# A change to a kernel

A Trainium2 kernel in Tile for eight cores. Each change is traced through the code before it is run; then its result is given, and at the end why.

## The inputs

From the reference program:

~~~python
kernel_name = 'mk_conv_attn_hybrid_d2_conv_nhwc96_b0d37e'
~~~

The reference program's inputs, by name, type and shape, before any split over the cores:

~~~text
x: bfloat16 [4, 64, 64, 96]
L0_conv_ln_gamma: bfloat16 [96]
L0_conv_ln_beta: bfloat16 [96]
L0_conv_W_in: bfloat16 [96, 4896]
L0_conv_b_in: bfloat16 [4896]
L0_conv_W_out: bfloat16 [96, 96]
L0_conv_b_out: bfloat16 [96]
L1_attn_Wqkv: bfloat16 [96, 288]
L1_attn_bqkv: bfloat16 [288]
L1_attn_Wff: bfloat16 [96, 96]
L1_attn_bff: bfloat16 [96]
L1_ffn_W1: bfloat16 [384, 96]
L1_ffn_b1: bfloat16 [384]
L1_ffn_W2: bfloat16 [96, 384]
L1_ffn_b2: bfloat16 [96]
~~~

## The kernel

This version passes the check below. Lines that stand in the diff are not repeated here, as marked.

~~~python
import numpy as np
import ml_dtypes
import concourse.bass as bass
from concourse import mybir
from concourse.libnrt import get_dma_mask_from_physical, logical_to_physical_core_id
from concourse.libnrt import PhysicalAddress
BF = mybir.dt.bfloat16
F32 = mybir.dt.float32
F16 = mybir.dt.float16
U16 = mybir.dt.uint16
AL = mybir.AluOpType
AF = mybir.ActivationFunctionType
ET = mybir.EngineType
C = 96
H = 48
T = 4096
CH = 512
NCH = T // CH
NG = 4
GRP = 512
MAGIC = float(3 * 2 ** 30)
def input_shard_spec():
    return {"x": (("core_a", "core_b"), None, None, None)}
def _tables():
    bf = np.zeros((128, 128 + 144 + 96 + 96 + 64 + 96 + 64 * 12), np.float32)
    off = {}
    pos = 0
    def put(name, arr):
        nonlocal pos
        off[name] = (pos, arr.shape[0], arr.shape[1])
        bf[: arr.shape[0], pos:pos + arr.shape[1]] = arr
        pos += arr.shape[1]
    put("ident", np.eye(128, dtype=np.float32))
    ind = np.zeros((128, 144), np.float32)
    for cg in range(3):
        for p in range(128):
            ind[p, cg * 48 + cg * 16 + p // 8] = 1.0
    put("ind", ind)
    j = -1.0 / 96.0
    jhi = float(np.float32(j).astype(ml_dtypes.bfloat16))
    put("jhi", np.full((96, 96), jhi, np.float32))
    put("jlo", np.full((96, 96), j - jhi, np.float32))
    oh = np.zeros((96, 64), np.float32)
    for k in range(8):
        oh[:, k * 8 + k] = 1.0
    put("oh", oh)
    hm = np.zeros((96, 96), np.float32)
    for h in range(6):
        hm[h * 16:(h + 1) * 16, h * 16:(h + 1) * 16] = 0.25
    put("hm", hm)
    sel = np.zeros((8, 8 * 96), np.float32)
    for k in range(8):
        sel[k, k * 96:(k + 1) * 96] = 1.0
    put("sel", sel)
    f = np.zeros((96, 288), np.float32)
# ... lines 56 to 62 stand in the diff
    nc = tc.nc
    out = outs[0]
    x = ins["x"]
    tab, off, ftab = _tables()
    tab_d = nc.inline_tensor(tab, name="tab_bf")
    ftab_d = nc.inline_tensor(ftab, name="tab_f32")
    W_in, b_in = ins["L0_conv_W_in"], ins["L0_conv_b_in"]
# ... lines 70 to 101 stand in the diff
    for i, eng in enumerate((nc.sync, nc.scalar, nc.sync, nc.scalar)):
        eng.dma_start(out=xt[:, 2 * i:2 * i + 2], in_=xv[:, 2 * i:2 * i + 2])
    tabs = cp.tile([128, tab.shape[1]], BF, name="tabs")
    nc.gpsimd.dma_start(out=tabs[:], in_=tab_d[:, :])
    ftabs = cp.tile([C, 288], F32, name="ftabs")
    nc.gpsimd.dma_start(out=ftabs[:], in_=ftab_d[:, :])
    def K(name):
        o, r, n = off[name]
        return tabs[0:r, o:o + n]
    ident = K("ident")
# ... lines 112 to 126 stand in the diff
    betab = cp.tile([C, 1], BF, name="betab")
    nc.scalar.dma_start(out=betab[:], in_=ins["L0_conv_ln_beta"].rearrange("(n o) -> n o", o=1))
    Wo = cp.tile([H, 2, C], BF, name="Wo")
    nc.sync.dma_start(out=Wo[:, 0, :], in_=ins["L0_conv_W_out"][bass.ds(hb_sp * H, H), :])
# ... lines 131 to 210 stand in the diff
            nc.vector.tensor_copy(z[:, m * CH:(m + 1) * CH], zp[:])
            sq = wp.tile([C, CH], BF, name="sq")
            nc.scalar.activation(sq[:], zp[:], AF.Square)
# ... lines 214 to 309 stand in the diff
            nc.sync.dma_start(out=ubc[:, cg, :],
                              in_=du[H + cg * 16:H + (cg + 1) * 16, c0 + 1:c0 + 1 + CH].rearrange("(a o) t -> a o t", o=1).to_broadcast([16, 8, CH]))
        yp = ytile([H, CH], "yp")
        for cg in range(3):
            def proj(base, name):
                p = big(name)
# ... lines 316 to 329 stand in the diff
            for sh in range(2):
                init = 0.0 if m == 0 else prev[cg][:, sh, CH - 1:CH]
                nc.vector.tensor_tensor_scan(g[:, sh, :], ap_[:, sh, :], bp_[:, sh, :], init, AL.mult, AL.add)
            prev[cg] = g
            cgp = wp.tile([128, 2, CH], BF, name="cgp")
            eng = nc.gpsimd if (m * 3 + cg) % 2 == 0 else nc.vector
            eng.tensor_tensor(cgp[:], c_s[:], g[:], AL.mult)
# ... lines 337 to 408 stand in the diff
        y1 = wp.tile([128, 4, C], F16, name="y1")
# ... lines 410 to 421 stand in the diff
            if r == 0:
                cnt = 0
                for s in range(1, 8):
                    ps = logical_to_physical_core_id(arm.logical + s, arm.node_id_4)
                    cnt += bin(get_dma_mask_from_physical(ps, arm.pa.phys)).count("1")
                cc.wait_inc(sem, cnt, acquire=[gath[:]])
                for s in range(8):
                    src = fin[:] if s == 0 else gath[:, s, grp, :]
                    for kk in range(2):
                        nc.gpsimd.dma_start(out=ov[s // 2, 2 * grp + kk, s % 2],
                                            in_=src[kk * 64:(kk + 1) * 64, :])
            else:
                pa, mask = peer(arm, 0)
                cc.remote_dma(gath[:, r, grp, :], fin[:], remote_sem=sem,
                              pid=pa.pnc, routing_id=pa.rid, dma_engine_mask=mask)
~~~

## The check

Each version is built for the chip and then run in the instruction-level simulator with its race detector on. The run must end, and the outputs must be finite and agree with the reference within bounds. A version can fail by a data race, a semaphore race, a deadlock, NaN or inf, wrong values, a read of memory that it has not written, or a refusal by the build. The simulator fills memory that was never written with NaN and refuses most reads of bytes that still belong to an earlier tile. Tile gives a tile its slot at its first write; tiles of one tag take their slots in the order in which the code first writes them, while other ready work may be reordered; a deadlock over slots is found when the kernel is built. The race detector takes semaphore waits and drains, with what follows from them, as order. Queue order serves between TensorE's matmuls and transposes, except in the row-tile case below; on another engine it does not order a compute instruction's write after an earlier compute instruction's read, whatever the distance. It also counts as data races, when nothing orders them, two engines on one PSUM bank and 32-partition quadrant, reads included; two matmuls from different row tiles of one tiling mode into one bank and quadrant; and two Pool instructions in which different Q7 cores both read or both write the same 16 partitions, the cores being counted from each operand's start partition. A wait on an engine's compute instruction covers its earlier compute instructions. Most reads of SBUF or PSUM bytes last written under another tensor's name are refused, padding included.

## Change 1, to the kernel above

~~~diff
--- before.py
+++ after.py
@@ -56,7 +56,7 @@
     f[:, 0:96] = np.eye(96) - 1.0 / 96.0
     for c in range(96):
         g = c // 3
-        f[g * 3:(g + 1) * 3, 96 + c] = 1.0 / (3.0 * T)
+        f[g * 3:(g + 1) * 3, 96 + c] = 1.0 / 3.0
     f[:, 192:288] = np.eye(96)
     return bf.astype(ml_dtypes.bfloat16), off, f
 def kernel(tc, ins, outs):
@@ -70,32 +70,24 @@
     with (
         tc.sbuf_pool(name="const", bufs=1) as cp,
         tc.sbuf_pool(name="work", bufs=2) as wp,
-        tc.psum_pool(name="psb", bufs=2) as psb,
-        tc.psum_pool(name="psm", bufs=1) as psm,
     ):
-        def big(name):
-            return psb.tile([128, 2, 512], F32, name=name, tag="big")
-        def misc(shape, dt, name):
-            return psm.tile(shape, dt, name=name, tag="misc", bufs=2)
-        def ytile(shape, name):
-            return psm.tile(shape, F32, name=name, tag="y", bufs=1)
         yo = cp.tile([H, NG * GRP], BF, name="yo")
         s1o = cp.tile([C, C], BF, name="s1o")
         gath = cp.tile([128, 8, NG, 384], BF, name="gath")
         with tc.collective(
             replica_groups=[list(range(8))],
             shared_outs=[yo[:], s1o[:], gath[:]],
-            sems=9,
+            sems=6 + NG,
         ) as cc:
             body(nc, tc, cc, ins, out, x, tab, off, tab_d, ftab_d, W_in, b_in,
-                 cp, wp, psb, psm, big, misc, ytile, yo, s1o, gath)
+                 cp, wp, yo, s1o, gath)
 def peer(arm, rank):
     logical = arm.logical - arm.logical % 8 + rank
     phys = logical_to_physical_core_id(logical, arm.node_id_4)
     pa = PhysicalAddress.from_phys(phys, node_id=arm.node_id_4)
     return pa, get_dma_mask_from_physical(arm.pa.phys, phys)
 def body(nc, tc, cc, ins, out, x, tab, off, tab_d, ftab_d, W_in, b_in,
-         cp, wp, psb, psm, big, misc, ytile, yo, s1o, gath):
+         cp, wp, yo, s1o, gath):
     nc.scalar.preload_act_table_set("natural_log_exp_and_others")
     xt = cp.tile([128, 8, 4, C], BF, name="xt")
     xv = x.rearrange("b h w c -> (b h w) c").rearrange("(m p j) c -> p m j c", p=128, j=4)
@@ -112,15 +104,19 @@
     i96 = ident[0:C, 0:C]
     hb_sp = nc.sync.partition_id() % 2
     hb_pe = nc.tensor.partition_id() % 2
-    NW = 2 * H + H + 3 * 768
+    NW = 3 * H + 3 * 768
     W = cp.tile([C + 1, NW], BF, name="W")
     b_in2 = b_in.rearrange("(o n) -> o n", o=1)
-    spans = [(2 * C, H, 0, 48), (0, H, H, 48), (C, H, 2 * H, 48),
-             (3 * C, 768, 3 * H, 768), (3 * C + 1536, 768, 3 * H + 768, 768),
-             (3 * C + 3072, 768, 3 * H + 1536, 768)]
-    for base, n, dst, step in spans:
-        nc.sync.dma_start(out=W[0:C, dst:dst + n], in_=W_in[:, bass.ds(hb_sp * step + base, n)])
-        nc.sync.dma_start(out=W[C:C + 1, dst:dst + n], in_=b_in2[:, bass.ds(hb_sp * step + base, n)])
+    big_in = W_in[:, 3 * C:].rearrange("c (k n) -> c k n", k=3)
+    big_b = b_in2[:, 3 * C:].rearrange("c (k n) -> c k n", k=3)
+    for base, dst in ((2 * C, 0), (0, H)):
+        nc.sync.dma_start(out=W[0:C, dst:dst + H], in_=W_in[:, bass.ds(hb_sp * H + base, H)])
+        nc.sync.dma_start(out=W[C:C + 1, dst:dst + H], in_=b_in2[:, bass.ds(hb_sp * H + base, H)])
+    Wv = W[:, 3 * H:].rearrange("c (k n) -> c k n", k=3)
+    nc.sync.dma_start(out=Wv[0:C], in_=big_in[:, :, bass.ds(hb_sp * 768, 768)])
+    nc.sync.dma_start(out=Wv[C:C + 1], in_=big_b[:, :, bass.ds(hb_sp * 768, 768)])
+    nc.sync.dma_start(out=W[0:C, 2 * H:3 * H], in_=W_in[:, bass.ds(hb_sp * H + C, H)])
+    nc.sync.dma_start(out=W[C:C + 1, 2 * H:3 * H], in_=b_in2[:, bass.ds(hb_sp * H + C, H)])
     AO, BO, CO = 3 * H, 3 * H + 768, 3 * H + 1536
     gam8 = cp.tile([8, C], BF, name="gam8")
     nc.scalar.dma_start(out=gam8[:], in_=ins["L0_conv_ln_gamma"].rearrange("(o n) -> o n", o=1).to_broadcast([8, C]))
@@ -131,80 +127,120 @@
     nc.sync.dma_start(out=Wo[:, 1, :], in_=ins["L0_conv_W_out"][bass.ds(H - hb_sp * H, H), :])
     Ib = cp.tile([C + 1, C], BF, name="Ib")
     nc.vector.tensor_copy(Ib[0:C, :], i96)
-    nc.scalar.dma_start(out=Ib[C:C + 1, :], in_=ins["L0_conv_b_out"].rearrange("(o n) -> o n", o=1))
+    nc.gpsimd.dma_start(out=Ib[C:C + 1, :], in_=ins["L0_conv_b_out"].rearrange("(o n) -> o n", o=1))
     Wqkv = cp.tile([C + 1, 288], BF, name="Wqkv")
-    nc.scalar.dma_start(out=Wqkv[0:C, :], in_=ins["L1_attn_Wqkv"][:, :])
-    nc.scalar.dma_start(out=Wqkv[C:C + 1, :], in_=ins["L1_attn_bqkv"].rearrange("(o n) -> o n", o=1))
+    nc.gpsimd.dma_start(out=Wqkv[0:C, :], in_=ins["L1_attn_Wqkv"][:, :])
+    nc.gpsimd.dma_start(out=Wqkv[C:C + 1, :], in_=ins["L1_attn_bqkv"].rearrange("(o n) -> o n", o=1))
     Wff = cp.tile([C, C], BF, name="Wff")
-    nc.scalar.dma_start(out=Wff[:], in_=ins["L1_attn_Wff"][:, :])
+    nc.gpsimd.dma_start(out=Wff[:], in_=ins["L1_attn_Wff"][:, :])
     bff = cp.tile([1, C], BF, name="bff")
-    nc.scalar.dma_start(out=bff[:], in_=ins["L1_attn_bff"].rearrange("(o n) -> o n", o=1))
+    nc.gpsimd.dma_start(out=bff[:], in_=ins["L1_attn_bff"].rearrange("(o n) -> o n", o=1))
     w1 = cp.tile([128, 3, C], BF, name="w1")
-    nc.scalar.dma_start(out=w1[:], in_=ins["L1_ffn_W1"].rearrange("(b p) c -> p b c", p=128))
+    nc.gpsimd.dma_start(out=w1[:], in_=ins["L1_ffn_W1"].rearrange("(b p) c -> p b c", p=128))
     w2 = cp.tile([C, 384], BF, name="w2")
-    nc.scalar.dma_start(out=w2[:], in_=ins["L1_ffn_W2"][:, :])
+    nc.gpsimd.dma_start(out=w2[:], in_=ins["L1_ffn_W2"][:, :])
     b1 = cp.tile([128, 3, 1], BF, name="b1")
-    nc.scalar.dma_start(out=b1[:], in_=ins["L1_ffn_b1"].rearrange("(b p o) -> p b o", p=128, o=1))
+    nc.gpsimd.dma_start(out=b1[:], in_=ins["L1_ffn_b1"].rearrange("(b p o) -> p b o", p=128, o=1))
     b2 = cp.tile([128, C], BF, name="b2")
-    nc.scalar.dma_start(out=b2[:], in_=ins["L1_ffn_b2"].rearrange("(o n) -> o n", o=1).to_broadcast([128, C]))
-    eps = cp.tile([128, 3], F32, name="eps")
+    nc.gpsimd.dma_start(out=b2[:], in_=ins["L1_ffn_b2"].rearrange("(o n) -> o n", o=1).to_broadcast([128, C]))
+    eps = cp.tile([128, 2], F32, name="eps")
     nc.vector.memset(eps[:, 0:1], 1e-5)
     nc.vector.memset(eps[:, 1:2], 1e-3)
-    nc.vector.memset(eps[:, 2:3], 0.0)
     ones = cp.tile([128, 128], BF, name="ones")
     nc.vector.memset(ones[:], 1.0)
+    onef = cp.tile([1, C], F32, name="onef")
+    nc.vector.memset(onef[:], 1.0)
     xT = cp.tile([C + 1, T], BF, name="xT")
-    xn = cp.tile([C + 1, T], BF, name="xn")
+    xn = cp.tile([C + 1, T], F16, name="xn")
     ua = cp.tile([C + 1, NG * GRP], BF, name="ua")
     nc.gpsimd.memset(xT[C:C + 1, :], 1.0)
     nc.gpsimd.memset(xn[C:C + 1, :], 1.0)
     nc.gpsimd.memset(ua[C:C + 1, :], 1.0)
+    du = cp.tile([C, T + 1], F16, name="du")
+    nc.vector.memset(du[:, 0:1], 0.0)
+    gd = cp.tile([H, T], F16, name="gd")
+    ysb = cp.tile([H, 2, NG * GRP], BF, name="ysb")
+    tsb = cp.tile([C, NG * GRP], BF, name="tsb")
+    M = cp.tile([C + 1, C], BF, name="M")
+    W1T = cp.tile([C, 3, 128], F16, name="W1T")
+    W2T = cp.tile([128, 3, C], F16, name="W2T")
+    b1f = cp.tile([128, 3], F32, name="b1f")
+    b2h = cp.tile([128, C], F16, name="b2h")
+    WqT = cp.tile([C, C + 1], BF, name="WqT")
+    s1 = cp.tile([C, C], BF, name="s1")
+    n1 = cp.tile([C, C], BF, name="n1")
+    e97 = cp.tile([1, C + 1], BF, name="e97")
+    nc.vector.memset(e97[:], 0.0)
+    nc.vector.memset(e97[:, C:C + 1], 1.0)
     def q_mul(ap16):
         u = ap16.bitcast(U16)
         nc.vector.tensor_scalar(u, u, MAGIC, MAGIC, AL.add, AL.subtract)
-    G = misc([C, C], F32, "G")
-    S = ytile([C, 1], "S")
+    def norm(src, dst, n, alloc, evac):
+        zc = alloc([C, n], "zc")
+        nc.tensor.matmul(zc[:], i96, src, start=True, stop=False)
+        nc.tensor.matmul(zc[:], K("jhi"), src, start=False, stop=False)
+        nc.tensor.matmul(zc[:], K("jlo"), src, start=False, stop=True)
+        sq = wp.tile([C, n], BF, name="sq2")
+        nc.scalar.activation(sq[:], zc[:], AF.Square)
+        zs = wp.tile([C, n], BF, name="zs")
+        evac(zs[:], zc[:])
+        vs = alloc([1, n], "vv")
+        nc.tensor.matmul(vs[:], ones[0:C, 0:1], sq[:], start=True, stop=True)
+        lv = wp.tile([1, n], F32, name="lv2")
+        nc.scalar.activation(lv[:], vs[:], AF.Ln, bias=eps[0:1, 0:1], scale=1.0 / 96.0)
+        rf = wp.tile([1, n], F32, name="rf2")
+        nc.scalar.activation(rf[:], lv[:], AF.Exp, scale=-0.5)
+        rb = alloc([C, n], "rb")
+        nc.tensor.matmul(rb[:], onef[:], rf[:], start=True, stop=True)
+        nc.vector.tensor_tensor(dst, zs[:], rb[:], AL.mult)
+    with (
+        tc.psum_pool(name="psb", bufs=2) as psb,
+        tc.psum_pool(name="psm", bufs=1) as psm,
+    ):
+        scan_phase(**{k: v for k, v in locals().items()})
+    with tc.psum_pool(name="pst", bufs=1) as pst:
+        tail_phase(**{k: v for k, v in locals().items() if k not in ("psb", "psm")})
+def scan_phase(nc, tc, cc, ins, cp, wp, psb, psm, yo, s1o, xt, K, ident, i96, hb_pe, W, AO, BO, CO,
+               gam8, betab, Wo, Ib, Wqkv, Wff, bff, w1, w2, b1, b2, eps, ones, xT, xn, ua, du, gd, ysb, tsb,
+               M, W1T, W2T, b1f, b2h, WqT, s1, n1, e97, q_mul, norm, ftabs, **_):
+    def big(name):
+        return psb.tile([128, 2, CH], F32, name=name, tag="big")
+    def misc(shape, dt, name):
+        return psm.tile(shape, dt, name=name, tag="misc", bufs=2)
+    def ytile(shape, name):
+        return psm.tile(shape, F32, name=name, tag="y", bufs=1)
+    bst = cp.tile([C, 8, 6], F32, name="bst")
     for m in range(8):
+        tp = psb.tile([C, 4, 128], BF, name="tp", tag="big") if m % 2 else misc([C, 4, 128], BF, "tp")
         for j in range(4):
-            t = xt[:, m, j, :]
-            nc.tensor.matmul(G[:], t, t, start=(m + j == 0), stop=(m == 7 and j == 3))
-            nc.tensor.matmul(S[:], t, ones[:, 0:1], start=(m + j == 0), stop=(m == 7 and j == 3))
+            nc.tensor.transpose(tp[:, j, :], xt[:, m, j, :], ident)
+        nc.vector.bn_stats(bst[:, m, :], tp[:].rearrange("c j p -> c (j p)"))
+        nc.scalar.copy(xT[0:C, m * CH:(m + 1) * CH].rearrange("c (p j) -> c j p", j=4), tp[:])
     st = cp.tile([C, 8], F32, name="st")
-    gd_ = cp.tile([C, C], F32, name="gdiag")
-    nc.vector.scalar_tensor_tensor(gd_[:], G[:], 1.0, ftabs[:, 192:288], AL.mult, AL.mult, accum_out=st[:, 0:1])
-    nc.vector.tensor_copy(st[:, 1:2], S[:])
+    nc.vector.bn_aggr(st[:, 0:2], bst[:].rearrange("c a b -> c (a b)"))
+    nc.vector.scalar_tensor_tensor(st[:, 1:2], st[:, 0:1], st[:, 0:1], st[:, 1:2], AL.mult, AL.add)
     gs = misc([C, 2], F32, "gs")
     nc.tensor.matmul(gs[:], ftabs[:, 96:192], st[:, 0:2], start=True, stop=True)
     nc.vector.tensor_copy(st[:, 2:4], gs[:])
-    nc.vector.tensor_tensor(st[:, 4:5], st[:, 3:4], st[:, 3:4], AL.mult)
-    nc.vector.tensor_tensor(st[:, 4:5], st[:, 2:3], st[:, 4:5], AL.subtract)
-    nc.scalar.activation(st[:, 5:6], st[:, 4:5], AF.Ln, bias=eps[0:C, 0:1])
+    nc.vector.scalar_tensor_tensor(st[:, 4:5], st[:, 2:3], st[:, 2:3], st[:, 3:4], AL.mult, AL.subtract)
+    nc.scalar.activation(st[:, 5:6], st[:, 4:5], AF.Ln, bias=eps[0:C, 0:1], scale=-1.0)
     nc.scalar.activation(st[:, 6:7], st[:, 5:6], AF.Exp, scale=-0.5)
-    nc.vector.scalar_tensor_tensor(st[:, 7:8], st[:, 3:4], -1.0, st[:, 6:7], AL.mult, AL.mult)
-    W1 = cp.tile([C + 1, C], BF, name="Wcen")
+    W1 = cp.tile([C + 1, C], F16, name="Wcen")
     nc.vector.tensor_scalar(W1[0:C, :], ftabs[:, 0:96], st[:, 6:7], None, AL.mult)
+    nc.vector.scalar_tensor_tensor(st[:, 7:8], st[:, 2:3], -1.0, st[:, 6:7], AL.mult, AL.mult)
     po = misc([1, C], F32, "po")
     nc.tensor.matmul(po[:], st[:, 7:8], ftabs[:, 0:96], start=True, stop=True)
     nc.vector.tensor_copy(W1[C:C + 1, :], po[:])
-    for m in range(8):
-        tp = misc([C, 4, 128], BF, "tp")
-        for j in range(4):
-            nc.tensor.transpose(tp[:, j, :], xt[:, m, j, :], ident)
-        dst = xT[0:C, m * CH:(m + 1) * CH].rearrange("c (p j) -> c j p", j=4)
-        if m % 2 == 0:
-            nc.vector.tensor_copy(dst, tp[:])
-        else:
-            nc.scalar.copy(dst, tp[:])
-    selg = cp.tile([8, 8, C], BF, name="selg")
+    selg = cp.tile([8, 8, C], F16, name="selg")
     nc.vector.tensor_tensor(selg[:], K("sel").rearrange("p (a b) -> p a b", a=8),
                             gam8[:, None, :].to_broadcast([8, 8, C]), AL.mult)
     betaf = cp.tile([C, 1], F32, name="betaf")
     nc.vector.tensor_copy(betaf[:], betab[:])
-    z = cp.tile([C, T], BF, name="z")
+    z = cp.tile([C, T], F16, name="z")
     oh = K("oh").rearrange("p (a b) -> p a b", a=8)
-    for grp in ((0, 2), (2, 8)):
-        lo, hi = grp
-        vs = ytile([8, CH], "vs")
+    last_exp = [None]
+    def layer_norm(lo, hi):
+        vs = psm.tile([8, CH], F32, name="vs", tag="kv", bufs=1)
         for m in range(lo, hi):
             zp = misc([C, CH], F32, "zp")
             nc.tensor.matmul(zp[:], W1[:], xT[:, m * CH:(m + 1) * CH], start=True, stop=True)
@@ -214,96 +250,62 @@
             nc.tensor.matmul(vs[:], oh[:, m, :], sq[:], start=(m == lo), stop=(m == hi - 1))
         lv = wp.tile([8, CH], F32, name="lv", bufs=1)
         nc.scalar.activation(lv[:], vs[:], AF.Ln, bias=eps[0:8, 1:2], scale=1.0 / 96.0)
-        rf = wp.tile([8, CH], F32, name="rf", bufs=1)
-        nc.scalar.activation(rf[:], lv[:], AF.Exp, scale=-0.5)
-        rh = wp.tile([8, 2, CH], BF, name="rh", bufs=1)
-        nc.vector.tensor_copy(rh[:, 0, :], rf[:])
-        nc.vector.tensor_tensor(rh[:, 1, :], rf[:], rh[:, 0, :], AL.subtract)
+        rf = wp.tile([8, CH], F16, name="rf", bufs=1)
+        last_exp[0] = nc.scalar.activation(rf[:], lv[:], AF.Exp, scale=-0.5)
         for m in range(lo, hi):
             rb = misc([C, CH], F32, "rb")
-            nc.tensor.matmul(rb[:], selg[:, m, :], rh[:, 0, :], start=True, stop=False)
-            nc.tensor.matmul(rb[:], selg[:, m, :], rh[:, 1, :], start=False, stop=True)
+            nc.tensor.matmul(rb[:], selg[:, m, :], rf[:], start=True, stop=True)
             sl = slice(m * CH, (m + 1) * CH)
             nc.vector.tensor_tensor(xn[0:C, sl], z[:, sl], rb[:], AL.mult)
             nc.vector.tensor_scalar(xn[0:C, sl], xn[0:C, sl], betaf[:], None, AL.add)
-    du = cp.tile([C, T + 1], BF, name="du")
-    nc.vector.memset(du[:, 0:1], 0.0)
-    gd = cp.tile([H, T], BF, name="gd")
-    for m in range(8):
-        sl = slice(m * CH, (m + 1) * CH)
-        dup = misc([C, CH], F32, "dup")
-        nc.tensor.matmul(dup[:], W[:, 0:C], xn[:, sl], start=True, stop=True)
-        nc.scalar.copy(du[:, m * CH + 1:(m + 1) * CH + 1], dup[:])
-    for m in range(8):
-        sl = slice(m * CH, (m + 1) * CH)
-        gp = misc([H, CH], F32, "gp")
-        nc.tensor.matmul(gp[:], W[:, C:C + H], xn[:, sl], start=True, stop=True)
-        gsb = wp.tile([H, CH], BF, name="gsb")
-        nc.scalar.activation(gsb[:], gp[:], AF.Sigmoid)
-        nc.gpsimd.tensor_tensor(gd[:, sl], gsb[:], du[0:H, m * CH + 1:(m + 1) * CH + 1], AL.mult)
-    w1h = cp.tile([128, 3, C], F16, name="w1h")
-    nc.vector.tensor_copy(w1h[:], w1[:])
-    q_mul(w1h[:])
-    w1b = cp.tile([128, 3, C], BF, name="w1b")
-    nc.vector.tensor_copy(w1b[:], w1h[:])
-    W1T = cp.tile([C, 3, 128], F16, name="W1T")
-    w2h = cp.tile([C, 384], F16, name="w2h")
-    nc.vector.tensor_copy(w2h[:], w2[:])
-    q_mul(w2h[:])
-    w2b = cp.tile([C, 384], BF, name="w2b")
-    nc.vector.tensor_copy(w2b[:], w2h[:])
-    W2T = cp.tile([128, 3, C], F16, name="W2T")
-    for b in range(3):
-        tp = misc([C, 128], BF, "tw1")
-        nc.tensor.transpose(tp[:], w1b[:, b, :], ident)
-        nc.vector.tensor_copy(W1T[:, b, :], tp[:])
-        tp2 = misc([128, C], BF, "tw2")
-        nc.tensor.transpose(tp2[:], w2b[:, b * 128:(b + 1) * 128], i96)
-        nc.vector.tensor_copy(W2T[:, b, :], tp2[:])
-    b1h = cp.tile([128, 3], F16, name="b1h")
-    nc.vector.tensor_copy(b1h[:], b1[:, :, 0])
-    q_mul(b1h[:])
-    b1f = cp.tile([128, 3], F32, name="b1f")
-    nc.vector.tensor_copy(b1f[:], b1h[:])
-    b2h = cp.tile([128, C], F16, name="b2h")
-    nc.vector.tensor_copy(b2h[:], b2[:])
-    q_mul(b2h[:])
-    WqT = cp.tile([C, C + 1], BF, name="WqT")
-    tq = misc([C, C + 1], BF, "tq")
-    nc.tensor.transpose(tq[:], Wqkv[:, 0:C], ident[0:C + 1, 0:C + 1])
-    nc.vector.tensor_copy(WqT[:], tq[:])
-    ysb = cp.tile([H, 2, NG * GRP], BF, name="ysb")
-    tsb = cp.tile([C, NG * GRP], BF, name="tsb")
-    kvp = psm.tile([C, C], F32, name="kvp", tag="kv", bufs=1)
+            dup = misc([C, CH], F32, "dup")
+            nc.tensor.matmul(dup[:], W[:, 0:C], xn[:, sl], start=True, stop=True)
+            nc.scalar.copy(du[:, m * CH + 1:(m + 1) * CH + 1], dup[:])
+    def gates():
+        for m in range(8):
+            sl = slice(m * CH, (m + 1) * CH)
+            gp = misc([H, CH], F32, "gp")
+            nc.tensor.matmul(gp[:], W[:, C:C + H], xn[:, sl], start=True, stop=True)
+            gsb = wp.tile([H, CH], F16, name="gsb")
+            sg = nc.scalar.activation(gsb[:], gp[:], AF.Sigmoid)
+            tc.add_manual_dep(sg.ins, last_exp[0].ins.name,
+                              mybir.DependencyInfo(mybir.DependencyClass.NoSync, mybir.DependencyReason.DATA),
+                              reason="one activation table switch")
+            nc.vector.tensor_tensor(gd[:, sl], gsb[:], du[0:H, m * CH + 1:(m + 1) * CH + 1], AL.mult)
+    def post_weights():
+        w1h = cp.tile([128, 3, C], F16, name="w1h")
+        nc.vector.tensor_copy(w1h[:], w1[:])
+        q_mul(w1h[:])
+        w1b = cp.tile([128, 3, C], BF, name="w1b")
+        nc.vector.tensor_copy(w1b[:], w1h[:])
+        w2h = cp.tile([C, 384], F16, name="w2h")
+        nc.vector.tensor_copy(w2h[:], w2[:])
+        q_mul(w2h[:])
+        w2b = cp.tile([C, 384], BF, name="w2b")
+        nc.vector.tensor_copy(w2b[:], w2h[:])
+        for b in range(3):
+            tp = misc([C, 128], BF, "tw1")
+            nc.tensor.transpose(tp[:], w1b[:, b, :], ident)
+            nc.vector.tensor_copy(W1T[:, b, :], tp[:])
+            tp2 = misc([128, C], BF, "tw2")
+            nc.tensor.transpose(tp2[:], w2b[:, b * 128:(b + 1) * 128], i96)
+            nc.vector.tensor_copy(W2T[:, b, :], tp2[:])
+        b1h = cp.tile([128, 3], F16, name="b1h")
+        nc.vector.tensor_copy(b1h[:], b1[:, :, 0])
+        q_mul(b1h[:])
+        nc.vector.tensor_copy(b1f[:], b1h[:])
+        nc.vector.tensor_copy(b2h[:], b2[:])
+        q_mul(b2h[:])
+        tq = misc([C, C + 1], BF, "tq")
+        nc.tensor.transpose(tq[:], Wqkv[:, 0:C], ident[0:C + 1, 0:C + 1])
+        nc.vector.tensor_copy(WqT[:], tq[:])
     ind = K("ind").rearrange("p (a b) -> p a b", a=3)
     prev = [None, None, None]
     xTv = xT[:].rearrange("c (k h w) -> c k h w", h=2, w=256)
-    def norm(src, dst, name):
-        zc = misc([C, GRP], F32, "zc" + name)
-        nc.tensor.matmul(zc[:], i96, src, start=True, stop=False)
-        nc.tensor.matmul(zc[:], K("jhi"), src, start=False, stop=False)
-        nc.tensor.matmul(zc[:], K("jlo"), src, start=False, stop=True)
-        sq = wp.tile([C, GRP], BF, name="sq2")
-        nc.scalar.activation(sq[:], zc[:], AF.Square)
-        zs = wp.tile([C, GRP], BF, name="zs")
-        nc.vector.tensor_copy(zs[:], zc[:])
-        vs = misc([1, GRP], F32, "vv" + name)
-        nc.tensor.matmul(vs[:], ones[0:C, 0:1], sq[:], start=True, stop=True)
-        lv = wp.tile([1, GRP], F32, name="lv2")
-        nc.scalar.activation(lv[:], vs[:], AF.Ln, bias=eps[0:1, 0:1], scale=1.0 / 96.0)
-        rf = wp.tile([1, GRP], F32, name="rf2")
-        nc.scalar.activation(rf[:], lv[:], AF.Exp, scale=-0.5)
-        rh = wp.tile([1, 2, GRP], BF, name="rh2")
-        nc.vector.tensor_copy(rh[:, 0, :], rf[:])
-        nc.vector.tensor_tensor(rh[:, 1, :], rf[:], rh[:, 0, :], AL.subtract)
-        rb = misc([C, GRP], F32, "rb" + name)
-        nc.tensor.matmul(rb[:], ones[0:1, 0:C], rh[:, 0, :], start=True, stop=False)
-        nc.tensor.matmul(rb[:], ones[0:1, 0:C], rh[:, 1, :], start=False, stop=True)
-        nc.vector.tensor_tensor(dst, zs[:], rb[:], AL.mult)
-    for m in range(NCH):
+    def chunk(m):
         c0 = m * CH
-        dbc = wp.tile([128, 3, CH], BF, name="dbc")
-        ubc = wp.tile([128, 3, CH], BF, name="ubc")
+        dbc = wp.tile([128, 3, CH], F16, name="dbc")
+        ubc = wp.tile([128, 3, CH], F16, name="ubc")
         for cg in range(3):
             nc.sync.dma_start(out=dbc[:, cg, :],
                               in_=du[cg * 16:(cg + 1) * 16, c0:c0 + CH].rearrange("(a o) t -> a o t", o=1).to_broadcast([16, 8, CH]))
@@ -316,14 +318,14 @@
                 for sh in range(2):
                     o = base + cg * 256 + sh
                     nc.tensor.matmul(p[:, sh, :], W[:, o:o + 255:2], xn[:, c0:c0 + CH], start=True, stop=True)
-                sb = wp.tile([128, 2, CH], BF, name=name + "s")
+                sb = wp.tile([128, 2, CH], F16, name=name + "s")
                 nc.scalar.copy(sb[:], p[:])
                 return sb
             a_s = proj(AO, "pa")
             b_s = proj(BO, "pb")
-            ap_ = wp.tile([128, 2, CH], BF, name="ap_")
+            ap_ = wp.tile([128, 2, CH], F16, name="ap_")
             nc.vector.tensor_tensor(ap_[:], a_s[:], dbc[:, cg:cg + 1, :].to_broadcast([128, 2, CH]), AL.mult)
-            bp_ = wp.tile([128, 2, CH], BF, name="bp_")
+            bp_ = wp.tile([128, 2, CH], F16, name="bp_")
             nc.gpsimd.tensor_tensor(bp_[:], b_s[:], ubc[:, cg:cg + 1, :].to_broadcast([128, 2, CH]), AL.mult)
             c_s = proj(CO, "pc")
             g = wp.tile([128, 2, CH], BF, name="g%d" % cg)
@@ -337,72 +339,95 @@
             for sh in range(2):
                 nc.tensor.matmul(yp[:], ind[:, cg, :], cgp[:, sh, :],
                                  start=(cg == 0 and sh == 0), stop=(cg == 2 and sh == 1))
+        return yp
+    def finish(m, yp):
+        c0 = m * CH
         nc.vector.tensor_tensor(ysb[:, :, m * 256:(m + 1) * 256],
                                 yp[:].rearrange("c (h w) -> c h w", h=2),
                                 gd[:, c0:c0 + CH].rearrange("c (h w) -> c h w", h=2), AL.mult)
-        if m % 2 == 1:
-            grp = m // 2
-            gs_ = slice(grp * GRP, (grp + 1) * GRP)
-            for arm in tc.SwitchCoreId([ET.Pool], n=128):
-                r = arm.logical % 8
-                pa, mask = peer(arm, r ^ 1)
-                cc.remote_dma(yo[:, gs_], ysb[:, 1 - r % 2, gs_], remote_sem=cc.sems[grp],
-                              pid=pa.pnc, routing_id=pa.rid, dma_engine_mask=mask)
-            cc.wait_inc(cc.sems[grp], 16, acquire=[yo[:, gs_]])
-            tp = misc([C, GRP], F32, "tps")
-            nc.tensor.matmul(tp[:], Ib[:], xTv[:, 2 * grp:2 * grp + 2, bass.ds(hb_pe, 1), :], start=True, stop=False)
-            nc.tensor.matmul(tp[:], Wo[:, 0, :], ysb[:, bass.ds(hb_pe, 1), gs_], start=False, stop=False)
-            nc.tensor.matmul(tp[:], Wo[:, 1, :], yo[:, gs_], start=False, stop=True)
-            nc.scalar.copy(tsb[:, gs_], tp[:])
-            norm(tsb[:, gs_], ua[0:C, gs_], "a")
-            kvt = big("kvt")
-            for s in range(4):
-                nc.tensor.matmul(kvt[:, s // 2, (s % 2) * 192:(s % 2) * 192 + 192],
-                                 ua[:, grp * GRP + s * 128:grp * GRP + (s + 1) * 128], Wqkv[:, C:3 * C], start=True, stop=True)
-            kvs = wp.tile([128, 2, 384], BF, name="kvs")
-            nc.scalar.copy(kvs[:], kvt[:, :, 0:384])
-            for s in range(4):
-                kk = kvs[:, s // 2, (s % 2) * 192:(s % 2) * 192 + 96]
-                vv = kvs[:, s // 2, (s % 2) * 192 + 96:(s % 2) * 192 + 192]
-                nc.tensor.matmul(kvp[:], vv, kk, start=(grp == 0 and s == 0), stop=(grp == 3 and s == 3))
-    s1 = cp.tile([C, C], BF, name="s1")
+    def send(idx, k0, k1):
+        cs = slice(k0 * 256, k1 * 256)
+        for arm in tc.SwitchCoreId([ET.Pool], n=128):
+            r = arm.logical % 8
+            pa, mask = peer(arm, r ^ 1)
+            cc.remote_dma(yo[:, cs], ysb[:, 1 - r % 2, cs], remote_sem=cc.sems[idx],
+                          pid=pa.pnc, routing_id=pa.rid, dma_engine_mask=mask)
+        cc.wait_inc(cc.sems[idx], 16, acquire=[yo[:, cs]])
+    def post(k0, k1):
+        n = (k1 - k0) * 256
+        cs = slice(k0 * 256, k1 * 256)
+        tp = misc([C, n], F32, "tps")
+        nc.tensor.matmul(tp[:], Ib[:], xTv[:, k0:k1, bass.ds(hb_pe, 1), :], start=True, stop=False)
+        nc.tensor.matmul(tp[:], Wo[:, 0, :], ysb[:, bass.ds(hb_pe, 1), cs], start=False, stop=False)
+        nc.tensor.matmul(tp[:], Wo[:, 1, :], yo[:, cs], start=False, stop=True)
+        nc.scalar.copy(tsb[:, cs], tp[:])
+        norm(tsb[:, cs], ua[0:C, cs], n, lambda sh, nm: misc(sh, F32, nm), nc.vector.tensor_copy)
+        kvt = big("kvt")
+        nt = n // 128
+        for s in range(nt):
+            nc.tensor.matmul(kvt[:, s // 2, (s % 2) * 192:(s % 2) * 192 + 192],
+                             ua[:, k0 * 256 + s * 128:k0 * 256 + (s + 1) * 128], Wqkv[:, C:3 * C], start=True, stop=True)
+        kvs = wp.tile([128, 2, 384], BF, name="kvs")
+        nc.scalar.copy(kvs[:, 0:nt // 2, :], kvt[:, 0:nt // 2, 0:384])
+        for s in range(nt):
+            kk = kvs[:, s // 2, (s % 2) * 192:(s % 2) * 192 + 96]
+            vv = kvs[:, s // 2, (s % 2) * 192 + 96:(s % 2) * 192 + 192]
+            nc.tensor.matmul(kvp[:], vv, kk, start=(k0 == 0 and s == 0), stop=(k1 == 8 and s == nt - 1))
+    layer_norm(0, 2)
+    yp0 = chunk(0)
+    layer_norm(2, 8)
+    gates()
+    finish(0, yp0)
+    post_weights()
+    kvp = psm.tile([C, C], F32, name="kvp", tag="kv", bufs=1)
+    finish(1, chunk(1))
+    finish(2, chunk(2))
+    send(0, 0, 2)
+    finish(3, chunk(3))
+    post(0, 2)
+    finish(4, chunk(4))
+    send(1, 2, 4)
+    finish(5, chunk(5))
+    post(2, 4)
+    finish(6, chunk(6))
+    send(2, 4, 6)
+    finish(7, chunk(7))
+    send(3, 6, 8)
+    post(4, 6)
+    post(6, 8)
     nc.vector.tensor_tensor(s1[:], kvp[:], K("hm"), AL.mult)
     for arm in tc.SwitchCoreId([ET.Pool], n=128):
         pa, mask = peer(arm, (arm.logical % 8) ^ 1)
-        cc.remote_dma(s1o[:], s1[:], remote_sem=cc.sems[4], pid=pa.pnc, routing_id=pa.rid, dma_engine_mask=mask)
-    cc.wait_inc(cc.sems[4], 16, acquire=[s1o[:]])
+        cc.remote_dma(s1o[:], s1[:], remote_sem=cc.sems[5], pid=pa.pnc, routing_id=pa.rid, dma_engine_mask=mask)
+    cc.wait_inc(cc.sems[5], 16, acquire=[s1o[:]])
     n1p = misc([C, C], F32, "n1p")
     nc.tensor.matmul(n1p[:], s1[:], Wff[:], start=True, stop=False)
     nc.tensor.matmul(n1p[:], s1o[:], Wff[:], start=False, stop=True)
-    n1 = cp.tile([C, C], BF, name="n1")
     nc.vector.tensor_copy(n1[:], n1p[:])
-    e97 = cp.tile([1, C + 1], BF, name="e97")
-    nc.vector.memset(e97[:], 0.0)
-    nc.vector.memset(e97[:, C:C + 1], 1.0)
     mp = misc([C + 1, C], F32, "mp")
     nc.tensor.matmul(mp[:], WqT[:], n1[:], start=True, stop=False)
     nc.tensor.matmul(mp[:], e97[:], bff[:], start=False, stop=True)
-    M = cp.tile([C + 1, C], BF, name="M")
     nc.vector.tensor_copy(M[:], mp[:])
+def tail_phase(nc, tc, cc, out, cp, wp, pst, gath, i96, tsb, ua, M, W1T, W2T, b1f, b2h, q_mul, norm, **_):
     for grp in range(NG):
         gs_ = slice(grp * GRP, (grp + 1) * GRP)
-        t2p = misc([C, GRP], F32, "t2p")
+        t2p = pst.tile([C, GRP], F32, name="t2p")
         nc.tensor.matmul(t2p[:], i96, tsb[:, gs_], start=True, stop=False)
         nc.tensor.matmul(t2p[:], M[:], ua[:, gs_], start=False, stop=True)
         t2 = wp.tile([C, GRP], BF, name="t2")
         nc.scalar.copy(t2[:], t2p[:])
         xq = wp.tile([C, GRP], F16, name="xq")
-        norm(t2[:], xq[:], "f")
+        norm(t2[:], xq[:], GRP, lambda sh, nm: pst.tile(sh, F32, name=nm), nc.vector.tensor_copy)
         q_mul(xq[:])
         h1 = wp.tile([128, 3, GRP], F16, name="h1", bufs=1)
         h2 = wp.tile([128, 3, GRP], F16, name="h2")
         for b in range(3):
-            hp = psb.tile([128, GRP], F32, name="hp", tag="big")
+            hp = pst.tile([128, GRP], F32, name="hp", bufs=2)
             nc.tensor.matmul(hp[:], W1T[:, b, :], xq[:], start=True, stop=True)
             nc.scalar.copy(h1[:, b, :], hp[:])
             nc.vector.tensor_scalar(h2[:, b, :], h1[:, b, :], b1f[:, b:b + 1], 0.0, AL.add, AL.max)
         q_mul(h2[:])
-        yq = ytile([128, 4, C], "yq")
+        yq = pst.tile([128, 4, C], F32, name="yq")
         for j in range(4):
             for b in range(3):
                 nc.tensor.matmul(yq[:, j, :], h2[:, b, j:GRP:4], W2T[:, b, :], start=(b == 0), stop=(b == 2))
@@ -410,12 +435,12 @@
         nc.scalar.copy(y1[:], yq[:])
         y2 = wp.tile([128, 4, C], F16, name="y2")
         nc.vector.tensor_tensor(y2[:], y1[:], b2h[:, None, :].to_broadcast([128, 4, C]), AL.add)
-        rs = misc([128, 4, C], F32, "rs")
+        rs = pst.tile([128, 4, C], F32, name="rs")
         for j in range(4):
             nc.tensor.matmul(rs[:, j, :], t2[:, j:GRP:4], i96, start=True, stop=True)
         fin = wp.tile([128, 384], BF, name="fin", bufs=4)
         nc.vector.tensor_tensor(fin[:].rearrange("p (a b) -> p a b", a=4), rs[:], y2[:], AL.add)
-        sem = cc.sems[5 + grp]
+        sem = cc.sems[6 + grp]
         ov = out.rearrange("b h w c -> b (h w c)").rearrange("b (k h q e) -> b k h q e", k=8, h=2, q=64)
         for arm in tc.SwitchCoreId([ET.Pool], n=128):
             r = arm.logical % 8
~~~

### Trace

1. Hunks in order.
   - `_tables`: the group averaging entries become 1/3.
   - Pools: the PSUM pools move into `body`, and `sems=6 + NG` gives 10.
   - W loads: the three wide spans merge through `Wv`. Weight DMAs move from the scalar queue to the gpsimd queue.
   - Constants: eps loses a column. `onef`, `xn` in F16, and early `du`, `gd`, `M`, `s1` and others are added.
   - `norm` is parametrised, and the code splits into `scan_phase` and `tail_phase`.
   - Statistics use `bn_stats`/`bn_aggr`. `vs` moves to tag "kv", and `rf` becomes F16.
   - Chunks become `chunk`/`finish`/`send`/`post`, with chunk 0 before `layer_norm(2, 8)`.
   - The tail uses the pool `pst`, and its semaphores start at 6.

2. W columns. The old spans put source 2C at 0, 0 at H and C at 2H, with stride 48 by `hb_sp`. The new lines write the same three. `big_in` spans 3C onward as [96, 3, 1536], and `bass.ds(hb_sp * 768, 768)` reaches 3C + 1536k + 768·hb, as the old bases 3C, 3C+1536 and 3C+3072 did. `Wv` is 3·768 = 2304 columns from 144, so column 144 + 768k matches AO, BO, CO. Rows 0–95 and row 96 are both loaded. All 2448 columns are covered.

3. Names through `locals()`. The outermost iterable of the comprehension is evaluated in `body`, so it yields body's locals, closure cells included. Every parameter of `scan_phase` is bound earlier: `hb_pe`, `i96`, `ftabs`, `e97`, `onef` (through `norm`), and `psb`/`psm` by the `with`. The rest falls into `**_`. `tail_phase` needs `pst`, `out`, `gath` and others, all bound. `kvp` is assigned before the first `post` call. No NameError arises.

4. PSUM space. Scan: big is 2 banks × 2 = 4, misc 2, y 1, kv 1: total 8. Tail: t2p, zc, vv, rb, yq and rs take one each, and hp takes 2: total 8. Each tile of the tail is at most one bank (yq is 4·96·4 = 1536 B). Both fill the eight banks exactly and fit.

5. Statistics. For m=0, tp is a misc tile, for m=1 a big tile, and so on to m=7. Four transposes fill all 512 columns, `bn_stats` reads them, and the scalar copy scatters (j, p) to column 4p + j. VectorE and ScalarE both read this bank: could they collide? Tile serializes any two engines on one bank within a tensor, so they are ordered. `bn_aggr` over 48 values gives mean and variance. `st[:, 1:2]` becomes mean² + var = E[x²]. With weights 1/3, gs holds the group mean in column 2 and E[x²] in column 3, replacing the old order. `st[:, 4:5]` = mean² − E[x²] = −var, and Ln with `scale=-1.0` and eps gives ln(var + 1e-5). `st[:, 7:8]` = −mean·rstd uses column 2 consistently. The removed eps column has no printed reader.

6. Dtypes. W1 (F16) meets xT (BF), and W (BF) meets xn (F16). Is a mixed 16-bit matmul refused? The Trainium skill does not say so, and no printed line forbids it, though this stays a residual risk. `onef` and `rf` are both F32, so the fp32 product in `norm` pairs like with like at K=1, N=512. `selg` and `rf` are both F16. The DMAs from du into dbc/ubc are F16 to F16, so no cast falls on the sync queue. The moved gpsimd DMAs do not need HWDGE, since none transposes.

7. Tag "kv", one slot. First writes run vs(0,2), vs(2,8), kvp. Each vs ends with its Ln read inside `layer_norm`, and kvp is first written in `post(0, 2)`. Its accumulation opens at k0=0, s=0 and closes at k1=8, s=3. Between those no other tile takes that bank, so no `first_mm` clears its bits. For vs(0,2), rows 2–7 receive zeros from the matmul, so Ln reads finite 1e-3 there.

8. Tag "y", one slot. yp0 is held across `layer_norm(2, 8)` and `gates`. Does either want "y"? vs left that tag, so neither does. `finish(0, yp0)` stands before `chunk(1)`, and each later chunk is finished at once. No slot cycle forms.

9. Chunk 0 reads xn columns 0–511 and du 0–512. `layer_norm(0, 2)` writes xn 0–1023 and du 1–1024, and the memset writes du 0. Chunk 7 reads du up to 4096, written by m=7. gd is written by `gates` before `finish(0)`.

10. Manual dependency. `add_manual_dep(sg.ins, last_exp[0].ins.name, ...)` makes the Sigmoid follow the second Exp; both are on ScalarE, so NoSync suits. Can a cycle arise? The second Exp needs vs of chunks 2–7, whose zp tiles precede every gp in misc order and need no Sigmoid. The first `layer_norm`'s du and chunk 0 do not need it either. The opposite reading would clash with the du path, but the reason string and argument order fit the first reading.

11. Misc, two slots, in `post`: tps, zc, vv, rb. zc needs the copy out of tps, vv needs the Square of zc, and rb needs the Ln and Exp that follow vv, so each finds a slot free or waits only for readers of earlier tiles. The final multiply frees rb. These waits all point backward. kvt takes a big slot and its full 0:384 halves are written by s=0..3 before the copy.

12. Exchange. `send(0, 0, 2)` follows finish(0) and finish(1), so ysb columns 0–511 are written; send(3) follows finish(7). Each uses its own semaphore 0–3 and waits for 16 from its sole peer. The s1 exchange uses 5, and the tail uses 6–9. Index 4 is unused, index 9 is within 10, and no two streams share a count. Both peers send before waiting, so no mutual hang. yo columns are acquired by the wait before `post` reads them.

13. Tail. W1T, W2T, b1f, b2h and M are written in `scan_phase` under names allocated in `body`. The yq groups per j run one after another, each complete before the next start. hp, rs and zc are wholly written before being read. Tile tracks the reuse of banks after the scan pools close.

14. Values. One F16 rf costs about 2^-11 relative, while F16 in the scan inputs has finer steps than BF. g stays BF as before. `norm` now carries rf in F32. Nothing here points outside the bounds.

15. Forecast: no fault was followed to an end. The riskiest new accesses are the early chunk 0 holding "y" and the shared reads of tp. The first is closed by `finish(0, yp0)` before `chunk(1)` together with `tag="kv"` for vs, the second by Tile's bank serialization. Mixed 16-bit matmuls and numeric margin remain the doubts. A pass is expected.

Verdict before the run: it passes the check (chance of passing: 77 in 100).

### Result

The version passed the check.

## Why change 1 passed

A near version read memory that it had not written, or went out of bounds:

~~~text
concourse.bass_interp.WorkerFailure: Worker process crashed during simulation: 1 (exit code 1), 2 (exit code 1), 3 (exit code 1), 4 (exit code 1), 5 (exit code 1), 6 (exit code 1), 7 (exit code 1), 8 (exit code 1)
Worker 1 raised RuntimeError: Attempt to read data for sbuf tensor gd_169 (id: 31) accessed memory that's uninitialized
(The other workers' errors are in this exception's `raised`, and on stderr.)
~~~

From that version to this one:

~~~diff
--- before.py
+++ after.py
@@ -57,5 +57,5 @@
     for c in range(96):
         g = c // 3
-        f[g * 3:(g + 1) * 3, 96 + c] = 1.0 / (3.0 * T)
+        f[g * 3:(g + 1) * 3, 96 + c] = 1.0 / 3.0
     f[:, 192:288] = np.eye(96)
     return bf.astype(ml_dtypes.bfloat16), off, f
@@ -241,5 +241,5 @@
     last_exp = [None]
     def layer_norm(lo, hi):
-        vs = ytile([8, CH], "vs")
+        vs = psm.tile([8, CH], F32, name="vs", tag="kv", bufs=1)
         for m in range(lo, hi):
             zp = misc([C, CH], F32, "zp")
@@ -300,5 +300,4 @@
         nc.tensor.transpose(tq[:], Wqkv[:, 0:C], ident[0:C + 1, 0:C + 1])
         nc.vector.tensor_copy(WqT[:], tq[:])
-    kvp = psm.tile([C, C], F32, name="kvp", tag="kv", bufs=1)
     ind = K("ind").rearrange("p (a b) -> p a b", a=3)
     prev = [None, None, None]
@@ -341,4 +340,7 @@
                 nc.tensor.matmul(yp[:], ind[:, cg, :], cgp[:, sh, :],
                                  start=(cg == 0 and sh == 0), stop=(cg == 2 and sh == 1))
+        return yp
+    def finish(m, yp):
+        c0 = m * CH
         nc.vector.tensor_tensor(ysb[:, :, m * 256:(m + 1) * 256],
                                 yp[:].rearrange("c (h w) -> c h w", h=2),
@@ -373,20 +375,22 @@
             nc.tensor.matmul(kvp[:], vv, kk, start=(k0 == 0 and s == 0), stop=(k1 == 8 and s == nt - 1))
     layer_norm(0, 2)
-    chunk(0)
+    yp0 = chunk(0)
     layer_norm(2, 8)
     gates()
+    finish(0, yp0)
     post_weights()
-    chunk(1)
-    chunk(2)
+    kvp = psm.tile([C, C], F32, name="kvp", tag="kv", bufs=1)
+    finish(1, chunk(1))
+    finish(2, chunk(2))
     send(0, 0, 2)
-    chunk(3)
+    finish(3, chunk(3))
     post(0, 2)
-    chunk(4)
+    finish(4, chunk(4))
     send(1, 2, 4)
-    chunk(5)
+    finish(5, chunk(5))
     post(2, 4)
-    chunk(6)
+    finish(6, chunk(6))
     send(2, 4, 6)
-    chunk(7)
+    finish(7, chunk(7))
     send(3, 6, 8)
     post(4, 6)
~~~

The place most easily broken is the gate multiply of chunk 0. `chunk(0)` now runs before `layer_norm(2, 8)` and `gates()`, yet the product for chunk 0 reads `gd[:, c0:c0 + CH]`, and only `gates()` writes `gd`.

In this version `chunk` stops at `return yp`. The multiply sits in `finish`, and `finish(0, yp0)` stands after `gates()`, so every `gd` column has its writer earlier in the code.

The near version kept the multiply inside `chunk` and called `chunk(0)` before `gates()`. Its message says exactly this: a read of tensor `gd_169` met uninitialized memory. Tile derives dependencies from the accesses traced so far, so a writer that comes later in the code cannot be waited for.

Splitting the function leaves `yp0` holding the only "y" slot across `layer_norm(2, 8)`. In the near version `vs` was `ytile([8, CH], "vs")`, on that same slot. Here `vs` has `tag="kv"`, and `kvp` is created after both `layer_norm` calls, so nothing written between `chunk(0)` and `finish(0, yp0)` wants "y".

The statistics weight differs too: 1/3 suits the mean that `bn_aggr` yields and the E[x²] that the line after it forms from mean and variance. The near version's run stops at `gd` and says nothing about that value.

On a chip. No chip run of this version is shown, and a pass in the simulator leaves that open.

The trace in hindsight. The forecast was right. Step 9 decides it: "gd is written by `gates` before `finish(0)`". Steps 7 and 8 close the slot question that the split raises, and step 5 rightly derives the 1/3 weight. Step 15 leaves the `gd` read out of its riskiest accesses, the "y" slot and the tp bank; the near version's message shows that the `gd` read was one that really broke. Step 5 gives columns 2 and 3 to `gs`, which has only two columns; they are the columns of `st` into which `gs` is copied. The pass settles, for this check, the mixed 16-bit matmul doubt of step 6, the numeric margin of step 14, and the argument order of `add_manual_dep` in step 10, which was partly inferred from the reason string, at least as far as the build accepts it.

To carry over. When a chunk of work is moved ahead of the phase that fills one of its inputs, check each read in it against the writer's place in the code, and check that a tile held across the gap shares no single-slot tag with what runs in between.
